# A change to a kernel

A Trainium2 kernel in Tile for eight cores. Each change is traced through the code before it is run; then its result is given, and at the end why.

## The inputs

From the reference program:

~~~python
kernel_name = 'mk_flamingo_gated_d2_seqx_r8_d6148a'
~~~

The reference program's inputs, by name, type and shape, before any split over the cores:

~~~text
x: bfloat16 [8, 128, 512]
ctx_4096: bfloat16 [8, 128, 512]
g_xattn: bfloat16 [2]
g_ffn: bfloat16 [2]
L0_xattn_Wq: bfloat16 [512, 4096]
L0_xattn_Wk: bfloat16 [512, 1024]
L0_xattn_Wv: bfloat16 [512, 1024]
L0_xattn_Wo: bfloat16 [4096, 512]
L0_xattn_q_norm_w: bfloat16 [128]
L0_xattn_k_norm_w: bfloat16 [128]
L0_ffn_w_gate: bfloat16 [1376, 512]
L0_ffn_w_up: bfloat16 [1376, 512]
L0_ffn_w_down: bfloat16 [512, 1376]
L1_ffn_router_w: bfloat16 [512, 16]
L1_ffn_router_b: bfloat16 [16]
L1_ffn_router_bias: bfloat16 [16]
L1_ffn_ew1: bfloat16 [16, 512, 128]
L1_ffn_eb1: bfloat16 [16, 128]
L1_ffn_ew2: bfloat16 [16, 512, 128]
L1_ffn_eb2: bfloat16 [16, 128]
L1_ffn_ew3: bfloat16 [16, 128, 512]
L1_ffn_eb3: bfloat16 [16, 512]
L1_ffn_sw1: bfloat16 [512, 256]
L1_ffn_sb1: bfloat16 [256]
L1_ffn_sw2: bfloat16 [512, 256]
L1_ffn_sb2: bfloat16 [256]
L1_ffn_sw3: bfloat16 [256, 512]
L1_ffn_sb3: bfloat16 [512]
~~~

## The kernel

This version passes the check below. Parts that the changes do not touch are left out, as marked.

~~~python
from concourse import bass, mybir
import concourse.tile as tile
from concourse.masks import make_identity
BF = mybir.dt.bfloat16
F32 = mybir.dt.float32
ACT = mybir.ActivationFunctionType
ALU = mybir.AluOpType
AX = mybir.AxisListType
ALL = ("core_a", "core_b", "hbm")
IPC = 172
HPC = 64
INTER = 1376
PACK = 8 * IPC + 11 * HPC
MAGIC = 12582912.0
class LTile:
    def __init__(self, rec, pool, shape, dt, name, tag, bufs, psum):
        self.rec, self.pool, self.shape, self.dt, self.name = rec, pool, list(shape), dt, name
        self.tag, self.bufs, self.psum = tag, bufs, psum
        self.ops, self.acc, self.tile, self.placed = [], [], None, False
    def __getitem__(self, idx):
        return LAp(self, (), [(0, d) for d in self.shape], list(self.shape), True)[idx]
    def get(self):
        if self.tile is None:
            self.tile = self.pool.tile(self.shape, self.dt, name=self.name, tag=self.tag, bufs=self.bufs)
        return self.tile
class LAp:
    def __init__(self, t, chain, box, shape, simple):
        self.t, self.chain, self.box, self.shp, self.simple = t, chain, box, shape, simple
    @property
    def n(self):
        r = 1
        for d in self.shp[1:]:
            r *= d
        return r
    def __getitem__(self, idx):
        if not isinstance(idx, tuple):
            idx = (idx,)
        box, shp, dims = list(self.box), [], list(self.shp)
        idx_full = idx + (slice(None),) * (len(dims) - len(idx))
        simple = self.simple
        for d, i in enumerate(idx_full):
            if isinstance(i, int):
                if self.simple:
                    box[d] = (box[d][0] + i, box[d][0] + i + 1)
                simple = False
            else:
                a, b, st = i.indices(dims[d])
                if self.simple:
                    box[d] = (box[d][0] + a, box[d][0] + b)
                if st != 1:
                    simple = False
                shp.append(len(range(a, b, st)))
        return LAp(self.t, self.chain + (("get", idx),), box, shp, simple)
    def rearrange(self, *a, **k):
        return LAp(self.t, self.chain + (("rearrange", a, k),), self.box, [self.shp[0], self.n], False)
    def unsqueeze(self, d):
        return LAp(self.t, self.chain + (("unsqueeze", (d,), {}),), self.box, self.shp[:d] + [1] + self.shp[d:], False)
    def to_broadcast(self, shape):
        return LAp(self.t, self.chain + (("to_broadcast", (shape,), {}),), self.box, list(shape), False)
    def real(self):
        x = self.t.get()
        for c in self.chain:
            x = x[c[1]] if c[0] == "get" else getattr(x, c[0])(*c[1], **c[2])
        return x
def lower(v):
    return v.real() if isinstance(v, LAp) else v
class Op:
    def __init__(self, i, eng):
        self.i, self.eng = i, eng
        self.calls, self.deps, self.tiles = [], set(), []
        self.dur, self.lat, self.out, self.prio, self.succ, self.fin = 0.0, 0.2, None, 0.0, [], None
        self.hold, self.alts, self.bump, self.chan = 0.0, [], 0.0, None
class Recorder:
    def __init__(self):
        self.ops, self.cutp, self.single, self.group, self.done = [], True, None, None, set()
    def engine(self, name, eng):
        rec = self
        class Proxy:
            def __getattr__(self, m):
                fn = getattr(eng, m)
                return lambda *a, **k: rec.add(name, m, fn, a, k)
            def cut(self):
                rec.cutp = True
        return Proxy()
    def access(self, op, ap, write):
        t = ap.t
        for o, box, w in t.acc:
            if o is op or o.i > op.i:
                continue
            if t.psum:
                hit = w or write or o.eng != op.eng or bool(o.alts)
            else:
                hit = (w or write) and all(a < d and c < b for (a, b), (c, d) in zip(box, ap.box))
            if hit:
                op.deps.add(o)
        t.acc.append((op, ap.box, write))
        if t not in op.tiles:
            op.tiles.append(t)
            t.ops.append(op)
    def new(self, eng):
        op = Op(len(self.ops), eng)
        self.ops.append(op)
        return op
    def call(self, eng, fn, reads=(), writes=(), dur=0.1, lat=0.2, after=(), hold=0.0):
        op = self.new(eng)
        op.calls.append(lambda: fn())
        for r in reads:
            self.access(op, r, False)
        for w in writes:
            self.access(op, w, True)
        op.deps.update(after)
        op.dur, op.lat, op.hold = dur, lat, hold
        self.cutp = True
        return op
    def add(self, eng, m, fn, a, k):
        out = k.get("out", a[0] if a else None)
        writes = [out] + ([k["accum_out"]] if k.get("accum_out") is not None else [])
        reads = [v for v in list(a[1:]) + [v for q, v in k.items() if q not in ("out", "accum_out")] if isinstance(v, LAp)]
        if self.single is not None:
            alt = self.single
            alt.eng = eng
            alt.calls.append(lambda: fn(*[lower(v) for v in a], **{q: lower(v) for q, v in k.items()}))
            alt.dur += self.cost(eng, m, out, reads, k, alt)
            return alt
        if self.group is not None and self.group.calls:
            op = self.group
            assert op.eng == eng
            op.calls.append(lambda: fn(*[lower(v) for v in a], **{q: lower(v) for q, v in k.items()}))
            for r in reads:
                self.access(op, r, False)
            for w in writes:
                self.access(op, w, True)
            op.dur += self.cost(eng, m, out, reads, k, op)
            return op
        prev = self.ops[-1] if self.ops else None
        if eng == "PE" and not self.cutp and prev is not None and prev.eng == "PE" and prev.out is out.t and len(prev.calls) < 16:
            op = prev
        else:
            op = self.new(eng)
            if self.group is not None:
                self.group = op
        self.cutp = False
        op.out = out.t
        op.calls.append(lambda: fn(*[lower(v) for v in a], **{q: lower(v) for q, v in k.items()}))
        for r in reads:
            self.access(op, r, False)
        for w in writes:
            self.access(op, w, True)
        op.dur += self.cost(eng, m, out, reads, k, op)
        return op
    def flex(self, *variants):
        first = len(self.ops)
        self.cutp = True
        self.group = Op(-1, None)
        variants[0]()
        self.group = None
        assert len(self.ops) == first + 1
        op = self.ops[first]
        op.alts = [(op.eng, op.dur, op.calls)]
        for v in variants[1:]:
            self.single = Op(op.i, None)
            v()
            alt, self.single = self.single, None
            op.alts.append((alt.eng, alt.dur, alt.calls))
        self.cutp = True
        return op
    def cost(self, eng, m, out, reads, k, op):
        n = max([out.n] + [r.n for r in reads]) if eng != "PE" else out.n
        ps = any(r.t.psum for r in reads)
        f32 = any(r.t.dt == F32 and r.n >= 32 for r in reads) or out.t.dt == F32
        ptr = sum(isinstance(k.get(q), LAp) for q in ("scale", "bias", "scalar", "scalar1"))
        if "dma" in m:
            op.lat = 2.1
            if eng == "Pool":
                self.npool = getattr(self, "npool", 0) + 1
                op.lat = 5.0 if self.npool <= 4 else 14.0
            size = out.n * out.shp[0] * 2
            if eng == "SP":
                return max(0.06, size / 330e3)
            return 0.53 if eng == "Pool" else 0.45
        if eng == "PE":
            return max(0.066 if m == "transpose" else 0.022, n * 0.000515)
        if eng == "Activation":
            return 0.09 + n * 0.00076 + 0.093 * (ptr + ("accum_out" in k))
        if eng == "Pool":
            if ALU.pow in (k.get("op"), k.get("op1")):
                return 0.35 + 0.16 * n
# ... lines 188 to 192 left out
    def schedule(self, dummy=None):
        ops = self.ops
        last = None
        for o in ops:
            for d in o.deps:
                d.succ.append(o)
            if o.eng == "SP":
                if last is not None:
                    o.deps.add(last)
                    last.succ.append(o)
                last = o
        for o in reversed(ops):
            o.prio = o.dur + o.hold + max([x.prio + (0.0 if x.eng == o.eng else o.lat) for x in o.succ], default=0.0)
        t = 0.0
        for o in ops:
            if o.eng == "SP":
                t += o.dur
                o.chan_end = t
        for o in ops:
            o.prio += o.bump
        free, ring, order = {}, {}, []
        left = {o: len(o.deps) for o in ops}
        ready = [o for o in ops if not left[o]]
        self.gaps = []
        def est(o, eng):
            t = free.get(eng, 0.0)
            for d in o.deps:
                same = d.eng == eng or (d.hold and eng == "SP")
                lat = (0.0 if eng in ("PE", "SP") else 0.06) if same and (d.lat < 1 or eng == "SP") else d.lat
                t = max(t, d.fin + lat)
            need = {}
            for x in o.tiles:
# ... lines 225 to 236 left out
        def options(o):
            best = None
            for a in o.alts or [(o.eng, o.dur, o.calls)]:
                t = est(o, a[0])
                if t is None:
                    return None
                if best is None or t + a[1] < best[0] + best[1][1] - 1e-9:
                    best = (t, a)
            return best
        while ready:
# ... lines 247 to 251 left out
            t0, b, alt = max((c for c in cand if c[2][0] == alt[0] and c[0] <= t0 + 0.12), key=lambda c: c[1].prio)
            b.eng, b.dur, b.calls = alt
            for x in b.tiles:
                if not x.placed:
                    x.placed = True
                    ring[x.tag].append(x)
            b.beg, b.fin = t0, t0 + b.dur
            free[b.eng] = b.fin
            if b.hold:
# ... lines 261 to 269 left out
    def fill(self, order, dummy):
        res, t, bank = [], 0.8, {}
        for o in order:
            if o.eng == "PE":
                n = int((o.beg - t - 0.2) * 0.8 / 0.066)
                for tag in ("C", "D"):
                    x = bank.get(tag)
                    if n >= 3 and (x is None or all(p in self.done and p.fin + 0.2 <= t + 0.3 for p in x.ops)):
                        res.append(dummy(n, tag))
                        break
                t = o.fin
# ... lines 281 to 283 left out
            self.done.add(o)
            res.append(o)
        return res
def input_shard_spec():
    return {
        "x": (ALL, None, None),
        "ctx_4096": (ALL, None, None),
        "L0_ffn_w_gate": (ALL, None),
        "L0_ffn_w_up": (ALL, None),
        "L0_ffn_w_down": (ALL, None),
    }
def kernel(tc, ins, outs):
    nc = tc.nc
    ins = {k: v[tuple(slice(None) for _ in v.shape)] for k, v in ins.items()}
    out = outs[0][:, :, :]
    rec = Recorder()
    V, S, G, T = (rec.engine(n, e) for n, e in (("DVE", nc.vector), ("Activation", nc.scalar), ("Pool", nc.gpsimd), ("PE", nc.tensor)))
    D = rec.engine("SP", nc.sync)
    groups = [list(range(8))]
    from contextlib import ExitStack
    with ExitStack() as st:
        cst = st.enter_context(tc.tile_pool(name="cst", bufs=1))
        wp = st.enter_context(tc.tile_pool(name="wp", bufs=1))
        ap_ = st.enter_context(tc.tile_pool(name="act", bufs=1))
        rot = st.enter_context(tc.tile_pool(name="rot", bufs=2))
        sm = st.enter_context(tc.tile_pool(name="sm", bufs=2))
        dr = st.enter_context(tc.tile_pool(name="dr", bufs=1, space=bass.MemoryType.DRAM))
        ps = st.enter_context(tc.tile_pool(name="ps", bufs=1, space=bass.MemoryType.PSUM))
        E = mybir.EngineType
        st.enter_context(tc.manual_schedule(engines={E.PE, E.Activation, E.DVE, E.SP, E.Pool}))
        class Pool:
            def __init__(self, pool, psum=False):
                self.pool, self.psum, self.k = pool, psum, 0
            def tile(self, shape, dt, name, tag=None, bufs=None):
                if tag is None:
                    self.k += 1
                    tag, bufs = f"{name}_u{self.k}", 1
                return LTile(rec, self.pool, shape, dt, name, tag, bufs or 1, self.psum)
        cst, wp, ap_, rot, sm_, ps, dr = Pool(cst), Pool(wp), Pool(ap_), Pool(rot), Pool(sm), Pool(ps, True), Pool(dr)
        class sm:
            @staticmethod
            def tile(shape, dt, name, bufs=None):
                n = 1
                for d in shape[1:]:
                    n *= d
                return sm_.tile(shape, dt, name, tag=f"s{n}_{dt}", bufs=16 if n <= 4 else 6)
        def pA(shape, dt=F32, name="pA"):
            return ps.tile(shape, dt, name=name, tag="A", bufs=4)
        def pB(shape, dt=F32, name="pB"):
            return ps.tile(shape, dt, name=name, tag="B", bufs=2)
        def pC(shape, dt=F32, name="pC"):
            return ps.tile(shape, dt, name=name, tag="C", bufs=1)
        def pD(shape, dt=F32, name="pD"):
            return ps.tile(shape, dt, name=name, tag="D", bufs=1)
# ... lines 338 to 344 left out
        def rt(shape, dt, name):
            tag, bufs = ring_of[name]
            return rot.tile(shape, dt, name=name, tag=tag, bufs=bufs)
        r1k = r2k = rt
        x_sb = ap_.tile([128, 512], BF, name="x_sb")
        ctx_sb = ap_.tile([128, 512], BF, name="ctx_sb")
        D.dma_start(out=ctx_sb[:], in_=ins["ctx_4096"].rearrange("o t d -> (o t) d"))
        S.dma_start(out=x_sb[:], in_=ins["x"].rearrange("o t d -> (o t) d"))
        warm_t = cst.tile([128, 2], F32, name="warm_t")
        V.memset(warm_t[:], 0.0)
        S.activation(out=warm_t[:, 1:2], in_=warm_t[:, 0:1], func=ACT.Exp).bump = 200.0
        ident = cst.tile([128, 128], BF, name="ident")
        rec.call("Pool", lambda: make_identity(nc, ident[:].real()), writes=[ident[:]], dur=0.6)
        def dummy(n, tag):
            op = Op(-1, "PE")
            def go():
                p = ps.pool.tile([128, 128], F32, name="pwarm", tag=tag, bufs=1)
                for _ in range(n):
                    nc.tensor.matmul(p[:], lhsT=ident[:].real(), rhs=ident[:].real(), start=True, stop=True)
            op.calls.append(go)
            return op
        fst_gu = ap_.tile([128, 2, 2, 512], BF, name="fst_gu", tag="stg0")
        fst_d = ap_.tile([64, INTER], BF, name="fst_d", tag="inter")
        Wq, Wk, Wv = ins["L0_xattn_Wq"], ins["L0_xattn_Wk"], ins["L0_xattn_Wv"]
        hold = {}
        def load_w4(t, src):
            hold["wq"] = nc.sync.dma_start(out=t[:].real(), in_=src.rearrange("(c p) n -> p c n", p=128))
        def w4(src, name):
            t = wp.tile([128, 4, 512], BF, name=name, tag="w4k", bufs=12)
            d = rec.call("SP", lambda: load_w4(t, src), writes=[t[:]], dur=1.59, lat=2.1)
            return t, d
        wk_sb, wv_sb, wq_sb = [None] * 2, [None] * 2, [None] * 8
        def lq(g):
            wq_sb[g], d = w4(Wq[:, g * 512:(g + 1) * 512], f"wq{g}")
            return d
        t = wp.tile([128, 4, 512], BF, name="wk0", tag="w4k", bufs=12)
# ... lines 381 to 398 left out
        for i in range(8):
            t = wp.tile([128, 4, 512], BF, name=f"wo{i}", tag=f"wo{i}", bufs=1)
            wo_op.append(D.dma_start(out=t[:], in_=Wo[i * 512:(i + 1) * 512, :].rearrange("(c p) n -> p c n", p=128)))
            wo_sb.append(t)
        ones = cst.tile([128, 1], BF, name="ones")
        V.memset(ones[:], 1.0)
        ones_row = cst.tile([1, 128], BF, name="ones_row")
        V.memset(ones_row[:], 1.0)
        g17 = cst.tile([32, 128], BF, name="g17")
        V.memset(g17[:], 1.0)
        gx = cst.tile([128, 2], BF, name="gx")
        gf = cst.tile([128, 2], BF, name="gf")
        qn = cst.tile([128, 1], BF, name="qn")
        kn = cst.tile([128, 1], BF, name="kn")
        G.dma_start(out=qn[:], in_=ins["L0_xattn_q_norm_w"].rearrange("(p o) -> p o", o=1))
        G.dma_start(out=kn[:], in_=ins["L0_xattn_k_norm_w"].rearrange("(p o) -> p o", o=1))
        wqk = cst.tile([128, 1], F32, name="wqk")
        tg = cst.tile([128, 4], F32, name="tg")
        t128 = cst.tile([128, 1], F32, name="t128")
        def transpose4(src, strided=False, name="tp"):
            T.cut()
            p = pB([128, 4, 128], BF, name=name)
            for c in range(4):
                s = src[:, c::4] if strided else src[:, c * 128:(c + 1) * 128]
                T.transpose(p[:, c, :], s, ident[:])
            return p
        negh = cst.tile([128, 4], F32, name="negh")
        G.memset(negh[:], -0.5)
        def rsqrt(dst, src, scale, e):
            w = src.shp[1]
            t = sm.tile([128, 4], F32, name="rsq_t")
            add = lambda E: E.tensor_scalar(out=t[:, 0:w], in0=src, scalar1=e / scale, scalar2=None, op0=ALU.add)
            if src.t.psum:
                add(V)
            else:
                rec.flex(lambda: add(V), lambda: add(G))
            G.tensor_tensor(out=dst, in0=t[:, 0:w], in1=negh[:, 0:w], op=ALU.pow)
        def stats(src, n=128):
            st_ = sm.tile([128, 6], F32, name="ln_st")
            V.bn_stats(out=st_[0:n], in_=src)
            mv = sm.tile([128, 2], F32, name="ln_mv")
            V.bn_aggr(out=mv[0:n], in_=st_[0:n])
            return mv
        def rstd_of(mv):
            rs = sm.tile([128, 1], F32, name="ln_rs")
            rsqrt(rs[:], mv[:, 1:2], 1.0, 1e-5)
            return rs
        def layernorm(src):
            mv = stats(src)
            rs = rstd_of(mv)
            xn = r1k([128, 512], BF, "ln_xn")
            V.tensor_scalar(out=xn[:], in0=src, scalar1=mv[:, 0:1], scalar2=rs[:], op0=ALU.subtract, op1=ALU.mult)
            return xn
        kvT = ap_.tile([128, 4, 256], BF, name="kvT")
        ccT = ap_.tile([128, 4, 128], BF, name="ccT")
# ... lines 454 to 458 left out
        v_sb = ap_.tile([128, 2, 1024], BF, name="v_sb")
        kT = [ap_.tile([128, 4, 256], BF, name=f"kT{i}") for i in range(2)]
        kvst = {}
        def kv_mm(half, which, t):
            T.cut()
            w = (wk_sb if which == "k" else wv_sb)[half]
            dst = pA([128, 512], name="p" + which)
            kvst[half, which, t] = dst
            for c in range(4):
                if (half, which, t, c) == (0, "k", 0, 2):
                    T.cut()
                T.matmul(dst[:], lhsT=kvT[:, c, t * 128:(t + 1) * 128], rhs=w[:, c, :], start=(c == 0), stop=(c == 3))
        def k_norm(half, t):
            pk = kvst[half, "k", t]
            k_sb = r1k([128, 512], BF, "k_sb")
            rec.flex(lambda: V.tensor_copy(out=k_sb[:], in_=pk[:]), lambda: S.copy(out=k_sb[:], in_=pk[:]))
            ksq = r1k([128, 512], BF, "ksq")
            kms = sm.tile([128, 4], F32, name="kms")
            for h in range(4):
                kh = k_sb[:, h * 128:(h + 1) * 128]
                V.scalar_tensor_tensor(out=ksq[:, h * 128:(h + 1) * 128], in0=kh, scalar=1.0, in1=kh, op0=ALU.mult, op1=ALU.mult, accum_out=kms[:, h:h + 1])
            rk = sm.tile([128, 4], F32, name="rk", bufs=3)
            rsqrt(rk[:], kms[:], 1.0 / 128, 1e-6)
            kvst[half, t] = (k_sb, rk)
        def k_dk(half, t):
            k_sb, rk = kvst[half, t]
            dk = r1k([128, 4, 128], BF, "dk")
            kvst[half, t] = (k_sb, dk)
            for h in range(4):
                V.tensor_scalar(out=dk[:, h, :], in0=ident[:], scalar1=rk[:, h:h + 1], scalar2=None, op0=ALU.mult)
            kvst[half, t] = (k_sb, dk)
        def v_ev(half, t):
            rec.flex(lambda: V.tensor_copy(out=v_sb[:, t, half * 512:(half + 1) * 512], in_=kvst[half, "v", t][:]), lambda: S.copy(out=v_sb[:, t, half * 512:(half + 1) * 512], in_=kvst[half, "v", t][:]))
        def k_tr(half, ts=(0, 1)):
            T.cut()
            for t in ts:
                k_sb, dk = kvst[half, t]
                pkt = pB([128, 4, 128], name="pkt")
                for h in range(4):
                    T.matmul(pkt[:, h, :], lhsT=k_sb[:, h * 128:(h + 1) * 128], rhs=dk[:, h, :], start=True, stop=True)
                dst = kT[half][:, :, t * 128:(t + 1) * 128]
                rec.flex(lambda: V.tensor_scalar(out=dst, in0=pkt[:], scalar1=wqk[:], scalar2=None, op0=ALU.mult),
                         lambda: S.activation(out=dst, in_=pkt[:], func=ACT.Copy, scale=wqk[:]))
        rq = ap_.tile([128, 32], F32, name="rq")
        psq, Ps, PTs, oTs, pss_, sums_, po_, qs_, qTs, nb_ = {}, {}, {}, {}, {}, {}, {}, {}, {}, {}
        py = [None]
        pq_ = {}
        def Q(g):
            T.cut()
            pq = pB([128, 4, 128], name="pq")
            for h in range(4):
                for c in range(4):
                    T.matmul(pq[:, h, :], lhsT=wq_sb[g][:, c, h * 128:(h + 1) * 128], rhs=kvT[:, c, 128:256], start=(c == 0), stop=(c == 3))
            pq_[g] = pq
        def QE(g):
            qT = ap_.tile([128, 4, 128], BF, name="qT", tag="qT", bufs=4)
            rec.flex(lambda: V.tensor_copy(out=qT[:], in_=pq_[g][:]), lambda: S.copy(out=qT[:], in_=pq_[g][:]))
            qTs[g] = qT
        def QS(g):
            qsq = r1k([128, 4, 128], BF, "qsq")
            q_ = qTs[g]
            rec.flex(lambda: V.tensor_tensor(out=qsq[:], in0=q_[:], in1=q_[:], op=ALU.mult),
                     lambda: S.activation(out=qsq[:], in_=q_[:], func=ACT.Square),
                     lambda: G.tensor_tensor(out=qsq[:], in0=q_[:], in1=q_[:], op=ALU.mult))
            qs_[g] = qsq
        def QM(g):
            pm = pC([128, 4], name="pqm")
            for h in range(4):
                T.matmul(pm[:, h:h + 1], lhsT=qs_[g][:, h, :], rhs=ones[:], start=True, stop=True)
            psq[g] = pm
        def QR(g):
            rsqrt(rq[:, g * 4:g * 4 + 4], psq[g][:], 1.0, 128e-6)
        def SC(g):
            T.cut()
            for j in range(2):
                pss = pA([128, 2, 256], name="psc")
                for h in range(2):
                    T.matmul(pss[:, h, :], lhsT=qTs[g][:, 2 * j + h, :], rhs=kT[g // 4][:, g % 4, :], start=True, stop=True)
                pss_[g, j] = pss
        def MX(g):
            for j in range(2):
                nmx = sm.tile([128, 2], F32, name="nmx", bufs=4)
                V.tensor_reduce(out=nmx[:], in_=pss_[g, j][:], axis=AX.X, op=ALU.max, negate=True)
                nb = sm.tile([128, 2], F32, name="nb", bufs=6)
                V.tensor_tensor(out=nb[:], in0=nmx[:], in1=rq[:, g * 4 + 2 * j:g * 4 + 2 * j + 2], op=ALU.mult)
                nb_[g, j] = nb
        def EX(g, j):
            if j == 0:
                Ps[g] = r2k([128, 4, 256], BF, "P")
                sums_[g] = sm.tile([128, 4], F32, name="sums", bufs=3)
            for h in range(2):
                hh = 2 * j + h
                S.activation(out=Ps[g][:, hh, :], in_=pss_[g, j][:, h, :], func=ACT.Exp, bias=nb_[g, j][:, h:h + 1],
                             scale=rq[:, g * 4 + hh:g * 4 + hh + 1], accum_out=sums_[g][:, hh:hh + 1])
        def NRM(g, fast=False):
            rs = sm.tile([128, 4], F32, name="rsum")
            V.reciprocal(out=rs[:], in_=sums_[g][:])
            P = Ps[g]
            def on_v():
                for h in range(4):
                    V.tensor_scalar(out=P[:, h, :], in0=P[:, h, :], scalar1=rs[:, h:h + 1], scalar2=None, op0=ALU.mult)
            rec.flex(on_v, lambda: G.tensor_tensor(out=P[:], in0=P[:], in1=rs[:].unsqueeze(2).to_broadcast([128, 4, 256]), op=ALU.mult))
        def PTR(g):
            T.cut()
            PT = r2k([128, 2, 512], BF, "PT")
# ... lines 564 to 579 left out
        def PV(g, eng="v"):
            T.cut()
            po = pC([128, 4, 128], name="po")
            for t in range(2):
                T.matmul(po[:].rearrange("p h q -> p (h q)"), lhsT=v_sb[:, t, g * 128:(g + 1) * 128], rhs=PTs[g][:, t, :], start=(t == 0), stop=(t == 1))
            oT = ap_.tile([128, 4, 128], BF, name="oT", tag="oT", bufs=8)
            rec.flex(lambda: V.tensor_copy(out=oT[:], in_=po[:]), lambda: S.copy(out=oT[:], in_=po[:]))
            oTs[g] = oT
        def WO(g):
            T.cut()
            if g == 0:
                py[0] = pD([128, 512], name="py_attn")
            for h in range(4):
                o = T.matmul(py[0][:], lhsT=oTs[g][:, h, :], rhs=wo_sb[g][:, h, :], start=(g == 0 and h == 0), stop=(g == 7 and h == 3))
                if g == 0:
                    o.deps.update(x for x in mine.ops if not x.hold)
        mine = ap_.tile([128, PACK], BF, name="mine")
        V.memset(mine[:, 8 * IPC + 10 * HPC:], 0.0)
        fsum = cst.tile([128, 4], F32, name="fsum")
        fneg = cst.tile([128, 4], F32, name="fneg")
        def ffn_sum(m):
            for b, n in ((0, 128), (1, IPC - 128)):
                k = 2 * m + b
                j = r1k([128, 512], BF, "fjunk")
                S.activation(out=j[0:n, :], in_=fst_gu[0:n, m, b, :], func=ACT.Identity, accum_out=fsum[0:n, k:k + 1])
        def ffn_sub(m):
            for b, n in ((0, 128), (1, IPC - 128)):
                k = 2 * m + b
                V.tensor_scalar(out=fneg[0:n, k:k + 1], in0=fsum[0:n, k:k + 1], scalar1=-1.0 / 512, scalar2=None, op0=ALU.mult)
                V.tensor_scalar(out=fst_gu[0:n, m, b, :], in0=fst_gu[0:n, m, b, :], scalar1=fneg[0:n, k:k + 1], scalar2=None, op0=ALU.add)
# ... lines 610 to 623 left out
        gath = ap_.tile([128, 8, PACK], BF, name="gath")
        p = transpose4(xn[:], name="tpx")
        rec.flex(lambda: V.tensor_copy(out=kvT[:, :, 128:256], in_=p[:]), lambda: S.copy(out=kvT[:, :, 128:256], in_=p[:]))
        V.scalar_tensor_tensor(out=wqk[:], in0=qn[:], scalar=128.0 ** 0.5, in1=kn[:], op0=ALU.mult, op1=ALU.mult)
        def enter(name, outs, sems):
            cm = tc.collective(replica_groups=groups, shared_outs=[o[:].real() for o in outs], sems=sems)
            hold[name] = (cm, cm.__enter__())
        def send(name, i, dst, src, leave):
            cm, cc = hold[name]
            inc = cc.remote_dma_broadcast_einops(dst[:].real(), src[:].real(), remote_sem=cc.sems[i], repeat="R p f -> S p R f")
            hold["trig"] = cc.last_trigger.ins.name
            cc.wait_inc(cc.sems[i], inc, acquire=[dst[:].real()])
            if leave:
                cm.__exit__(None, None, None)
        rec.call("Pool", lambda: enter("g", [gath], 1), writes=[gath[:]], dur=0.2, after=[ident.ops[0]]).bump = 100.0
        def tanhs():
            S.activation(out=tg[:, 0:2], in_=gx[:], func=ACT.Tanh).deps.add(hold["qr6"])
            S.activation(out=tg[:, 2:4], in_=gf[:], func=ACT.Tanh).deps.add(hold["qr6"])
            V.tensor_scalar(out=t128[:], in0=tg[:, 2:3], scalar1=128.0, scalar2=None, op0=ALU.mult)
        def cct():
            mvc = stats(ctx_sb[:])
            ctc = r1k([128, 512], BF, "ctc")
            V.tensor_scalar(out=ctc[:], in0=ctx_sb[:], scalar1=mvc[:, 0:1], scalar2=None, op0=ALU.subtract)
            p = transpose4(ctc[:], name="tpcc")
            sc = 128.0 ** -0.5
            rec.flex(lambda: V.tensor_scalar(out=ccT[:], in0=p[:], scalar1=sc, scalar2=None, op0=ALU.mult),
                     lambda: S.activation(out=ccT[:], in_=p[:], func=ACT.Copy, scale=sc))
        def kv_half(half):
            for t in range(2):
                kv_mm(half, "k", t)
                k_norm(half, t)
                k_dk(half, t)
                k_tr(half, (t,))
            for t in range(2):
                kv_mm(half, "v", t)
                v_ev(half, t)
# ... lines 660 to 663 left out
        ffn_tr(2)
        trig0 = (lambda: rec.call("Pool", lambda: send("g", 0, gath, mine, True), reads=[mine[:]], writes=[gath[:]], dur=0.3, lat=1.5, after=[hold["qr4"]], hold=11.8))
        kv_half(0)
        for g in range(8):
# ... lines 668 to 674 left out
            if g == 7:
                hold["qr6"] = rec.ops[-1]
            if g == 7:
                hold["qr4"] = rec.ops[-1]
# ... lines 679 to 688 left out
        rw = cst.tile([128, 4, 16], BF, name="rw")
        G.dma_start(out=rw[:], in_=ins["L1_ffn_router_w"].rearrange("(p c) n -> p c n", c=4)).deps.add(hold["qr6"])
        rb = cst.tile([1, 16], BF, name="rb")
        G.dma_start(out=rb[:], in_=ins["L1_ffn_router_b"].unsqueeze(0)).deps.add(hold["qr6"])
        rbias = cst.tile([128, 16], BF, name="rbias")
        G.dma_start(out=rbias[:], in_=ins["L1_ffn_router_bias"].partition_broadcast(128)).deps.add(hold["qr6"])
        bst = cst.tile([18, 2, 128], BF, name="bst")
        G.dma_start(out=bst[0:16, 0, :], in_=ins["L1_ffn_eb1"][:, :]).deps.add(hold["qr6"])
        G.dma_start(out=bst[16:18, 0, :], in_=ins["L1_ffn_sb1"].rearrange("(b n) -> b n", b=2)).deps.add(hold["qr6"])
        tanhs()
        S.activation(out=warm_t[:, 1:2], in_=sums_[7][:, 3:4], func=ACT.Silu)
        cct()
        def moe_consts():
            b12 = cst.tile([128, 2, 18], F32, name="b12")
            pb = pC([128, 2, 18], BF, name="pb")
            for m in range(2):
                T.transpose(pb[:, m, :], bst[:, m, :], ident[0:18, 0:18]).deps.add(pdn[0].ops[0])
            rec.flex(lambda: V.tensor_copy(out=b12[:], in_=pb[:]), lambda: S.copy(out=b12[:], in_=pb[:]))
            ramp_i = cst.tile([128, 16], mybir.dt.int32, name="ramp_i")
            G.iota(ramp_i[:], pattern=[[1, 16]], base=0, channel_multiplier=0)
            ramp = cst.tile([128, 16], F32, name="ramp")
            V.tensor_scalar(out=ramp[:], in0=ramp_i[:], scalar1=-(2.0 ** -20), scalar2=None, op0=ALU.mult)
            hold["c"] = (b12, ramp)
        x1b = r1k([128, 512], BF, "x1b")
        V.scalar_tensor_tensor(out=x1b[:], in0=py[0][:], scalar=tg[:, 0:1], in1=x_sb[:], op0=ALU.mult, op1=ALU.add)
        mv1 = stats(x1b[:])
        rs1 = rstd_of(mv1)
        hold["rs1"] = rec.ops[-1]
        G.dma_start(out=bst[0:16, 1, :], in_=ins["L1_ffn_eb2"][:, :]).deps.add(hold["rs1"])
        G.dma_start(out=bst[16:18, 1, :], in_=ins["L1_ffn_sb2"].rearrange("(b n) -> b n", b=2)).deps.add(hold["rs1"])
        b3 = cst.tile([17, 512], BF, name="b3")
        G.dma_start(out=b3[0:16, :], in_=ins["L1_ffn_eb3"][:, :]).deps.add(hold["rs1"])
        G.dma_start(out=b3[16:17, :], in_=ins["L1_ffn_sb3"].unsqueeze(0)).deps.add(hold["rs1"])
        rs1g = sm.tile([128, 1], F32, name="rs1g")
        V.tensor_scalar(out=rs1g[:], in0=rs1[:], scalar1=1.0 / 128, scalar2=None, op0=ALU.mult)
        x1 = ap_.tile([128, 512], F32, name="x1", tag="x1")
        ew = {}
        for e4 in range(4):
            for nm in ("L1_ffn_ew1", "L1_ffn_ew2"):
                t = wp.tile([128, 4, 512], BF, name=f"{nm}_{e4}", tag="w4k", bufs=12)
                src = ins[nm][e4 * 4:(e4 + 1) * 4].rearrange("e (p c) n -> p e (c n)", p=128)
                ew[nm, e4] = t
                if e4 == 0 and nm == "L1_ffn_ew1":
                    def first(t=t, src=src):
                        d = nc.sync.dma_start(out=t[:].real(), in_=src)
                        tc.add_manual_dep(d.ins, hold["trig"], mybir.DependencyInfo(mybir.DependencyClass.Sync, mybir.DependencyReason.DATA), reason="after the gather starts")
                    rec.call("SP", first, writes=[t[:]], dur=1.59, lat=2.1, after=[trig])
                else:
                    D.dma_start(out=t[:], in_=src)
            t = wp.tile([128, 4, 512], BF, name=f"ew3_{e4}", tag="w4k", bufs=12)
            D.dma_start(out=t[:], in_=ins["L1_ffn_ew3"][e4 * 4:(e4 + 1) * 4].rearrange("e p n -> p e n"))
            ew["L1_ffn_ew3", e4] = t
        sw = {}
        for nm in ("L1_ffn_sw1", "L1_ffn_sw2"):
            t = wp.tile([128, 4, 256], BF, name=nm)
            D.dma_start(out=t[:], in_=ins[nm].rearrange("(p c) n -> p c n", c=4))
            sw[nm] = t
        sw3 = wp.tile([128, 2, 512], BF, name="sw3")
# ... lines 747 to 750 left out
        V.scalar_tensor_tensor(out=x1[:], in0=py[0][:], scalar=tg[:, 0:1], in1=x_sb[:], op0=ALU.mult, op1=ALU.add)
        x1l = ap_.tile([128, 512], BF, name="x1l")
        rec.flex(lambda: V.tensor_tensor(out=x1l[:], in0=x1[:], in1=x1b[:], op=ALU.subtract), lambda: G.tensor_tensor(out=x1l[:], in0=x1[:], in1=x1b[:], op=ALU.subtract))
        tI = cst.tile([128, 128], BF, name="tI")
        rec.flex(lambda: V.tensor_scalar(out=tI[:], in0=ident[:], scalar1=t128[:], scalar2=None, op0=ALU.mult),
                 lambda: S.activation(out=tI[:], in_=ident[:], func=ACT.Copy, scale=t128[:])).deps.add(hold["rs1"])
        inter = ap_.tile([128, INTER], BF, name="inter", tag="inter")
        intT = ap_.tile([128, 11, 128], BF, name="intT")
# ... lines 759 to 761 left out
        def GU(g4):
            T.cut()
            r0, r1 = chunks[g4]
            pgu = [pA([128, (r1 - r0) * IPC], name="pgate"), pA([128, (r1 - r0) * IPC], name="pup")]
            for m in range(2):
                for c in range(4):
                    T.matmul(pgu[m][:].rearrange("p (r i) -> p r i", r=r1 - r0),
                             lhsT=xT[:, c, :], rhs=gath[:, r0:r1, (m * 4 + c) * IPC:(m * 4 + c + 1) * IPC],
                             start=(c == 0), stop=(c == 3))
            pgus[g4] = pgu
        def IN(g4):
# ... lines 773 to 782 left out
            E = (V, V, V, V, V)[g4]
# ... lines 784 to 786 left out
        def m_rng(g4):
            m0, m1 = (r * IPC // 128 for r in chunks[g4])
            return m0, m1 if g4 < len(chunks) - 1 else 11
# ... lines 790 to 798 left out
            if m1 < 11:
                rec.flex(lambda: V.tensor_copy(out=intT[:, m0:m1, :], in_=pit[:, 0:n, :]), lambda: S.copy(out=intT[:, m0:m1, :], in_=pit[:, 0:n, :]))
            else:
                rec.flex(lambda: V.tensor_copy(out=intT[:, m0:10, :], in_=pit[:, 0:n - 1, :]), lambda: S.copy(out=intT[:, m0:10, :], in_=pit[:, 0:n - 1, :]))
                rec.flex(lambda: V.tensor_copy(out=intT[0:96, 10, :], in_=pit[0:96, n - 1, :]), lambda: S.copy(out=intT[0:96, 10, :], in_=pit[0:96, n - 1, :]))
        def DN(g4):
            m0, m1 = m_rng(g4)
            for h in range(2):
                T.cut()
                for mm in range(m0, m1):
                    k = 128 if mm < 10 else 96
                    T.matmul(pdn[h][:].rearrange("p (r i) -> p r i", r=4), lhsT=intT[0:k, mm, :],
                             rhs=gath[0:k, h * 4:h * 4 + 4, 8 * IPC + mm * HPC:8 * IPC + (mm + 1) * HPC], start=(mm == 0), stop=(mm == 10))
        for g4 in range(len(chunks)):
            GU(g4)
            IN(g4)
            IT(g4)
            DN(g4)
        late = [o for o in rec.ops if o.tiles and o.out is not None and o.out.name in ("pup", "pit") and o.eng == "PE"]
        pX = pA([128, 512], name="pX")
        T.cut()
        T.matmul(pX[:], lhsT=ident[:], rhs=x1b[:], start=True, stop=False).deps.update(late)
        T.matmul(pX[:], lhsT=ident[:], rhs=x1l[:], start=False, stop=False)
        moe_consts()
        b12, ramp = hold["c"]
        dsg = r2k([128, 512], F32, "dsg")
        dcl = r2k([128, 512], F32, "dcl")
        for h in (1, 0):
            S.activation(out=dsg[:, h * 256:h * 256 + 256], in_=pdn[h][:], func=ACT.Sign)
        S.activation(out=warm_t[:, 1:2], in_=dsg[:, 0:1], func=ACT.Exp)
        for h in (0, 1):
            V.tensor_scalar(out=dcl[:, h * 256:h * 256 + 256], in0=pdn[h][:], scalar1=-1.0, scalar2=127.0 / 128, op0=ALU.max, op1=ALU.min)
        dz = r2k([128, 512], F32, "dz")
        V.scalar_tensor_tensor(out=dz[:], in0=dsg[:], scalar=-(0.5 - 2.0 ** -16) / 128, in1=dcl[:], op0=ALU.mult, op1=ALU.add)
        dn = r1k([128, 512], BF, "x2b")
        V.tensor_scalar(out=dn[:], in0=dz[:], scalar1=MAGIC / 128, scalar2=MAGIC / 128, op0=ALU.add, op1=ALU.subtract)
        T.cut()
        T.matmul(pX[:], lhsT=tI[:], rhs=dn[:], start=False, stop=True).bump = 20.0
        T.cut()
        ptx = pB([128, 4, 128], name="ptx")
        for c in range(4):
            T.matmul(ptx[:, c, :], lhsT=x1b[:, c * 128:(c + 1) * 128], rhs=ident[:], start=True, stop=False)
            T.matmul(ptx[:, c, :], lhsT=dn[:, c * 128:(c + 1) * 128], rhs=tI[:], start=False, stop=True)
        p = ptx
        T.cut()
        pX3 = pA([128, 512], name="pX3")
        T.matmul(pX3[:], lhsT=ident[:], rhs=x1b[:], start=True, stop=False).deps.update(late)
        T.matmul(pX3[:], lhsT=ident[:], rhs=x1l[:], start=False, stop=False)
        T.matmul(pX3[:], lhsT=tI[:], rhs=dn[:], start=False, stop=False)
        mv2 = stats(pX[:])
        rs2 = rstd_of(mv2)
        xT = r1k([128, 4, 128], BF, "xT")
        rec.flex(lambda: V.tensor_copy(out=xT[:], in_=p[:]), lambda: S.copy(out=xT[:], in_=p[:]))
        psim = pC([128, 128], name="psim")
        for c in range(4):
            T.matmul(psim[:], lhsT=xT[:, c, :], rhs=ccT[:, c, :], start=(c == 0), stop=(c == 3))
        nm1 = sm.tile([128, 1], F32, name="nm1")
        V.tensor_reduce(out=nm1[:], in_=psim[:], axis=AX.X, op=ALU.max, negate=True)
        nb1 = sm.tile([128, 1], F32, name="nb1")
        V.tensor_tensor(out=nb1[:], in0=nm1[:], in1=rs2[:], op=ALU.mult)
        P1 = r1k([128, 128], F32, "P1")
        s1 = sm.tile([128, 1], F32, name="s1")
        S.activation(out=P1[:], in_=psim[:], func=ACT.Exp, bias=nb1[:], scale=rs2[:], accum_out=s1[:])
        r1 = sm.tile([128, 1], F32, name="r1")
        V.reciprocal(out=r1[:], in_=s1[:])
        P1b = r1k([128, 128], BF, "P1b")
        V.tensor_scalar(out=P1b[:], in0=P1[:], scalar1=r1[:], scalar2=tg[:, 1:2], op0=ALU.mult, op1=ALU.mult)
        T.cut()
        T.matmul(pX3[:], lhsT=P1b[:], rhs=ctx_sb[:], start=False, stop=True)
        x3 = ap_.tile([128, 512], F32, name="x3", tag="x1")
        xn = layernorm(pX3[:])
        rec.flex(lambda: V.tensor_copy(out=x3[:], in_=pX3[:]), lambda: S.copy(out=x3[:], in_=pX3[:]))
        p = transpose4(xn[:], strided=True, name="tpm")
        xT = r1k([128, 4, 128], BF, "xT")
        rec.flex(lambda: V.tensor_copy(out=xT[:], in_=p[:]), lambda: S.copy(out=xT[:], in_=p[:]))
        pl = pC([128, 16], name="pl")
        for c in range(4):
            T.matmul(pl[:], lhsT=xT[:, c, :], rhs=rw[:, c, :], start=(c == 0), stop=False)
        T.matmul(pl[:], lhsT=ones_row[:], rhs=rb[:], start=False, stop=True)
        lm = sm.tile([128, 1], F32, name="lm")
        V.tensor_reduce(out=lm[:], in_=pl[:], axis=AX.X, op=ALU.max, negate=True)
        le = sm.tile([128, 16], F32, name="le")
        ls = sm.tile([128, 1], F32, name="ls")
        S.activation(out=le[:], in_=pl[:], func=ACT.Exp, bias=lm[:], scale=1.0, accum_out=ls[:])
        S.activation(out=warm_t[:, 1:2], in_=ls[:], func=ACT.Silu)
        lr = sm.tile([128, 1], F32, name="lr")
        V.reciprocal(out=lr[:], in_=ls[:])
        sco = sm.tile([128, 16], F32, name="sco")
        V.scalar_tensor_tensor(out=sco[:], in0=le[:], scalar=lr[:], in1=rbias[:], op0=ALU.mult, op1=ALU.add)
        key = sm.tile([128, 4, 4], F32, name="key")
        V.tensor_tensor(out=key[:].rearrange("p g e -> p (g e)"), in0=sco[:], in1=ramp[:], op=ALU.add)
        gm = sm.tile([128, 8], F32, name="gm")
        V.memset(gm[:], -1e30)
        V.tensor_reduce(out=gm[:, 0:4], in_=key[:], axis=AX.X, op=ALU.max)
        gt = sm.tile([128, 8], F32, name="gt")
        V.max(out=gt[:], in_=gm[:])
        kp = sm.tile([128, 4], F32, name="kp")
        V.tensor_scalar(out=kp[:], in0=gm[:, 0:4], scalar1=gt[:, 1:2], scalar2=None, op0=ALU.is_ge)
        pen = sm.tile([128, 4], F32, name="pen")
        V.tensor_scalar(out=pen[:], in0=kp[:], scalar1=1e30, scalar2=1e30, op0=ALU.mult, op1=ALU.subtract)
        mk = sm.tile([128, 4, 4], F32, name="mk")
        V.tensor_tensor(out=mk[:], in0=key[:], in1=pen[:].unsqueeze(2).to_broadcast([128, 4, 4]), op=ALU.add)
        et = sm.tile([128, 8], F32, name="et")
        V.max(out=et[:], in_=mk[:].rearrange("p g e -> p (g e)"))
        gate = sm.tile([128, 16], BF, name="gate")
        V.scalar_tensor_tensor(out=gate[:], in0=mk[:].rearrange("p g e -> p (g e)"), scalar=et[:, 1:2], in1=sco[:], op0=ALU.is_ge, op1=ALU.mult)
        def gate_t():
            pg = pC([16, 128], BF, name="pgt")
            T.transpose(pg[:], gate[:], ident[:])
            rec.flex(lambda: V.tensor_copy(out=g17[0:16, :], in_=pg[:]), lambda: S.copy(out=g17[0:16, :], in_=pg[:]))
        hall = ap_.tile([128, 18, 128], BF, name="hall", tag="oT2")
        def HM(e4):
            T.cut()
            ne = 2 if e4 == "s" else 4
            b0 = 16 if e4 == "s" else e4 * 4
            ph = [pA([128, 4, 128], name="ph1"), pA([128, 4, 128], name="ph2")]
            for m, nm in enumerate(("1", "2")):
                for e in range(ne):
                    for c in range(4):
                        if e4 == "s":
                            w = sw["L1_ffn_sw" + nm][:, c, e * 128:(e + 1) * 128]
                        else:
                            w = ew["L1_ffn_ew" + nm, e4][:, e, c * 128:(c + 1) * 128]
                        T.matmul(ph[m][:, e, :], lhsT=w, rhs=xT[:, c, :], start=(c == 0), stop=(c == 3))
            sl = r1k([128, 4, 128], BF, "msl")
            if e4 in (1, 2):
                up = r1k([128, 4, 128], BF, "mhg")
                for e in range(ne):
                    S.activation(out=sl[:, e, :], in_=ph[0][:, e, :], func=ACT.Silu, bias=b12[:, 0, b0 + e:b0 + e + 1], scale=1.0)
                for e in range(ne):
                    S.activation(out=up[:, e, :], in_=ph[1][:, e, :], func=ACT.Identity, bias=b12[:, 1, b0 + e:b0 + e + 1], scale=1.0)
                V.tensor_tensor(out=hall[:, b0:b0 + 4, :], in0=up[:], in1=sl[:], op=ALU.mult)
                return
            for e in range(ne):
                bi = b0 + e
                S.activation(out=sl[:, e, :], in_=ph[0][:, e, :], func=ACT.Silu, bias=b12[:, 0, bi:bi + 1], scale=1.0)
                V.scalar_tensor_tensor(out=hall[:, bi, :], in0=ph[1][:, e, :], scalar=b12[:, 1, bi:bi + 1], in1=sl[:, e, :], op0=ALU.add, op1=ALU.mult)
        gd = dr.tile([16, 128], BF, name="gd")
        gB = wp.tile([128, 16, 128], BF, name="gB", tag="wo0", bufs=1)
        def gate_store():
            nc.gpsimd.dma_start(out=gd[:].real(), in_=g17[0:16, :].real())
        def gate_load(i):
            nc.sync.dma_start(out=gB[:, i * 8:i * 8 + 8, :].real().rearrange("p e t -> p (e t)"),
                              in_=gd[i * 8:i * 8 + 8, :].real().rearrange("e t -> (e t)").partition_broadcast(128))
        def GM(e4):
            he = hall[:, e4 * 4:e4 * 4 + 4, :]
            V.tensor_tensor(out=he, in0=he, in1=gB[:, e4 * 4:e4 * 4 + 4, :], op=ALU.mult)
        pyh = [pD([128, 256], name="pym0"), pC([128, 256], name="pym1")]
        def YM(e4, h):
            T.cut()
            c = slice(h * 256, h * 256 + 256)
            k = len(rec.ops)
            if e4 == "s":
                for e in range(2):
                    T.matmul(pyh[h][:], lhsT=hall[:, 16 + e, :], rhs=sw3[:, e, c], start=False, stop=(e == 1))
            else:
                for e in range(4):
                    T.matmul(pyh[h][:], lhsT=hall[:, e4 * 4 + e, :], rhs=ew["L1_ffn_ew3", e4][:, e, c], start=False, stop=False)
            for o in rec.ops[k:]:
                o.bump = 4.0 * (1 - h)
        gate_t()
        rec.call("Pool", gate_store, reads=[g17[0:16, :]], writes=[gd[:]], dur=0.53, lat=2.1)
        for i in range(2):
            rec.call("SP", lambda i=i: gate_load(i), reads=[gd[i * 8:i * 8 + 8, :]], writes=[gB[:, i * 8:i * 8 + 8, :]], dur=0.8, lat=2.1)
        for e4 in (0, 1, 2, 3, "s"):
            k = len(rec.ops)
            HM(e4)
            for o in rec.ops[k:]:
                o.bump = -12.0 if e4 == "s" else -2.0 * e4
        for h in range(2):
            T.cut()
            T.matmul(pyh[h][:], lhsT=g17[0:17, :], rhs=b3[:, h * 256:h * 256 + 256], start=True, stop=False)
        for e4 in range(4):
            GM(e4)
        res = [ap_.tile([128, 256], BF, name=f"res{h}") for h in range(2)]
        for h in range(2):
            for e4 in (0, 1, 2, 3, "s"):
                YM(e4, h)
            c = slice(h * 256, h * 256 + 256)
            V.scalar_tensor_tensor(out=res[h][:], in0=pyh[h][:], scalar=tg[:, 3:4], in1=x3[:, c], op0=ALU.mult, op1=ALU.add)
        every = [ap_.tile([128, 8, 256], BF, name=f"every{h}", tag=f"stg{h}") for h in range(2)]
        outv = out.rearrange("r p f -> p r f")
        rec.call("Pool", lambda: enter("o", every, 2), writes=[every[0][:], every[1][:]], dur=0.3, after=[pdn[0].ops[0]])
        def store(h):
            nc.sync.dma_start(out=outv[:, :, h * 256:h * 256 + 256], in_=every[h][:].real())
        for h in range(2):
            rec.call("Pool", lambda h=h: send("o", h, every[h], res[h], h == 1), reads=[res[h][:]], writes=[every[h][:]], dur=0.6, lat=2.5)
            rec.call("SP", lambda h=h: store(h), reads=[every[h][:]], dur=1.6)
        for o in rec.schedule(dummy):
            for c in o.calls:
                c()
~~~

## The check

Each version is built for the chip and then run in the instruction-level simulator with its race detector on. The run must end, and the outputs must be finite and agree with the reference within bounds. A version can fail by a data race, a semaphore race, a deadlock, NaN or inf, wrong values, a read of memory that it has not written, or a refusal by the build. The simulator fills memory that was never written with NaN and refuses most reads of bytes that still belong to an earlier tile. Tile gives a tile its slot at its first write; tiles of one tag take their slots in the order in which the code first writes them, while other ready work may be reordered; a deadlock over slots is found when the kernel is built.

## Change 1, to the kernel above

~~~diff
--- before.py
+++ after.py
@@ -1,5 +1,6 @@
 from concourse import bass, mybir
 import concourse.tile as tile
+from concourse.libnrt import PhysicalAddress, get_dma_mask_from_physical, logical_to_physical_core_id
 from concourse.masks import make_identity
 BF = mybir.dt.bfloat16
 F32 = mybir.dt.float32
@@ -976,14 +977,35 @@
                 YM(e4, h)
             c = slice(h * 256, h * 256 + 256)
             V.scalar_tensor_tensor(out=res[h][:], in0=pyh[h][:], scalar=tg[:, 3:4], in1=x3[:, c], op0=ALU.mult, op1=ALU.add)
-        every = [ap_.tile([128, 8, 256], BF, name=f"every{h}", tag=f"stg{h}") for h in range(2)]
+        every = [ap_.tile([128, 7, 256], BF, name=f"every{h}", tag=f"stg{h}") for h in range(2)]
         outv = out.rearrange("r p f -> p r f")
         rec.call("Pool", lambda: enter("o", every, 2), writes=[every[0][:], every[1][:]], dur=0.3, after=[pdn[0].ops[0]])
-        def store(h):
-            nc.sync.dma_start(out=outv[:, :, h * 256:h * 256 + 256], in_=every[h][:].real())
+        def to_rank0(h):
+            cm, cc = hold["o"]
+            dst, src = every[h][:].real(), res[h][:].real()
+            if h == 0:
+                cc.wait_entry_barrier(synchronizes=[dst, every[1][:].real()])
+            for arm in tc.SwitchCoreId([mybir.EngineType.Pool], n=256):
+                r, node = arm.logical % 8, arm.node_id_4
+                phys = [logical_to_physical_core_id(arm.logical - r + i, node) for i in range(8)]
+                masks = [get_dma_mask_from_physical(p, phys[0]) for p in phys]
+                if r:
+                    pa = PhysicalAddress.from_phys(phys[0], node_id=node)
+                    cc.remote_dma(dst[:, r - 1, :], src, remote_sem=cc.sems[h], pid=pa.pnc, routing_id=pa.rid, dma_engine_mask=masks[r])
+                else:
+                    cc.wait_inc(cc.sems[h], sum(m.bit_count() for m in masks[1:]), acquire=[dst])
+            if h == 1:
+                cm.__exit__(None, None, None)
+        def store(h, own):
+            c = slice(h * 256, h * 256 + 256)
+            if own:
+                nc.sync.dma_start(out=outv[:, 0, c], in_=res[h][:].real())
+            else:
+                nc.sync.dma_start(out=outv[:, 1:8, c], in_=every[h][:].real())
         for h in range(2):
-            rec.call("Pool", lambda h=h: send("o", h, every[h], res[h], h == 1), reads=[res[h][:]], writes=[every[h][:]], dur=0.6, lat=2.5)
-            rec.call("SP", lambda h=h: store(h), reads=[every[h][:]], dur=1.6)
+            rec.call("Pool", lambda h=h: to_rank0(h), reads=[res[h][:]], writes=[every[h][:]], dur=0.4, lat=1.6)
+            rec.call("SP", lambda h=h: store(h, True), reads=[res[h][:]], dur=0.2)
+            rec.call("SP", lambda h=h: store(h, False), reads=[every[h][:]], dur=1.4)
         for o in rec.schedule(dummy):
             for c in o.calls:
                 c()
~~~

### Trace

1. The diff in order.
   - Hunk 1 imports three names from `concourse.libnrt`. It touches no buffer.
   - Hunk 2 shrinks `every[h]` from `[128, 8, 256]` to `[128, 7, 256]` BF, tags `stg0` and `stg1`.
   - Next, `send("o", ...)` becomes `to_rank0(h)`: a switch over core ids on Pool, one `remote_dma` on ranks 1 to 7, one `wait_inc` on rank 0, and semaphores `cc.sems[0]` and `cc.sems[1]`.
   - Then `store(h)` becomes two stores. One writes `outv[:, 0, c]` from `res[h]`, the other `outv[:, 1:8, c]` from `every[h]`.
   - Last, the op list gets one Pool op and two SP ops per half.

2. Shapes and bytes. `every[h]` is 7 * 256 * 2 = 3584 bytes per partition, where it was 4096. `fst_gu`, also under `stg0`, is 2 * 2 * 512 * 2 = 4096 bytes, so slot `stg0` does not grow and `stg1` can only shrink or stay. No space question arises.

3. Indices of the sender. For r = 1 the target is `dst[:, 0, :]`, for r = 4 `dst[:, 3, :]`, for r = 7 `dst[:, 6, :]`. Each is `[128, 256]`, as is `src = res[h]`. The seven slices are disjoint and fill the whole tile on rank 0. In `store`, `outv[:, 1:8, c]` is `[128, 7, 256]` and matches `every[h]`, with block r - 1 going to output row r. `outv[:, 0, c]` is `[128, 256]` and takes rank 0's own `res[h]`. The column range is computed inside `store` from its own h, so the late-bound outer `c` does no harm. On rank 0 the layout is right.

4. Does rank 0 wait for the right count? The line is `cc.wait_inc(cc.sems[h], sum(m.bit_count() for m in masks[1:]), acquire=[dst])`. Each sender passes `dma_engine_mask=masks[r]`, built by the same `get_dma_mask_from_physical(p, phys[0])`, so the receiver's sum is over the same masks as the seven sends. The Trainium skill's DMA page says that each participating engine's last descriptor posts a +1, so one increment per mask bit is a plausible unit. It does not state how a remote DMA with a mask counts, and the helper's body is not printed. Each half has its own semaphore (`enter("o", every, 2)` gives two), so half 1's early increments cannot fill half 0's count. Nothing printed contradicts the count.

5. Is the destination free on rank 0 when a peer writes? `every[0]` inherits `stg0` from `fst_gu`. The entry op lists both `every` tiles as writes, after `pdn[0].ops[0]`, and `cc.wait_entry_barrier(synchronizes=[dst, every[1][:].real()])` precedes the first send. It runs for h = 0 only, but names both tiles, and the h = 1 op comes later: both Pool ops write-depend on the entry op, while the printed list does not directly tie h = 1 after h = 0. Their `every` tiles differ and their `res` tiles differ. Half 0's `YM` ops carry a bump of 4.0 against 0 for half 1, and `res[0]` is recorded first, so half 0 is meant to be ready first. The scheduler is partly left out, so that order is not certain, though the old `leave` at h == 1 rested on it too. No fault is established here.

6. Who reads `res[h]`? The remote send reads it on ranks 1 to 7, and the added SP store reads it on all ranks. Two reads do not conflict, and nothing rewrites `res`. The writer is the DVE op `V.scalar_tensor_tensor(out=res[h][:], ...)`, recorded as a write, so both readers depend on it. This closes.

7. Now the second store. `rec.call("SP", lambda h=h: store(h, False), reads=[every[h][:]], ...)` is outside the switch. So every core, not rank 0 alone, issues `nc.sync.dma_start(out=outv[:, 1:8, c], in_=every[h][:].real())`. The question is who writes `every[h]` on ranks 1 to 7.

8. Trace rank 1, half 0. The arm has r = 1, so the true branch runs: `phys[0]` is the only target, `pa.pnc` and `pa.rid` name rank 0, and the bytes land in rank 0's `every[0][:, 0, :]`. The `else` branch is skipped, so there is no wait and no acquire. No arm on any rank names `phys[1]` as destination. Rank 2 sends to `phys[0]`, and so do ranks 4 and 7. No memset, copy or local DMA of `every` is printed either. The `rec.call` entry `writes=[every[h][:]]` is only the recorder's bookkeeping and moves no bytes. The removed `send` wrote every rank's tile, because its broadcast used `repeat="R p f -> S p R f"`. The replacement has no counterpart on ranks 1 to 7.

9. What does rank 1's store then read? For h = 0 the slot `stg0` was earlier `fst_gu`: `ffn_sub` writes `fst_gu[0:n, m, b, :]` in place. The 3584 bytes of `every[0]` lie in the 4096 bytes of that slot, so they hold another tile's data or were never filled by this tile. For h = 1 the only printed holder of `stg1` is `every[1]`. If a left-out line puts another tile there, those bytes are stale in the same way, and if not, they are NaN. In both cases the DMA reads seven blocks that nothing wrote under the name `every`.

10. Could a rank other than 0 be excused? The store has no rank test, so the access itself takes place on seven cores. Whether the check compares the output of all cores or only of rank 0 is not printed. The design plainly assumes that rank 0's output alone counts, since ranks 1 to 7 would also put their own `res[h]` in row 0. That assumption could save the values but not the read: the check refuses most reads of bytes still belonging to an earlier tile. Doubt remains over whether the tracker treats the collective's `shared_outs`, or the traced remote write in the other arms, as having handed these bytes to the new tile.

11. Remaining places, briefly. Operand legality: `src` and `dst` are BF SBUF on DMA, with no PSUM operand. Pool waits only inside rank 0's arm, and seven senders feed it, so no cyclic wait shows. The first SP store is ordered by `reads=[res[h][:]]`. On rank 0 the second store follows the Pool op with `acquire=[dst]`, so it reads landed data. `hold["trig"]` is no longer set for "o", but its only printed reader was bound to the earlier gather.

12. Weighing. On rank 0 the path looks sound: slices, counts and ordering agree. On ranks 1 to 7 the store of `every[h]` reads a tile that no rank fills there, on every schedule, and half 0 lies over the old `fst_gu` bytes. That is met at the first such store, before any comparison of outputs. NaN in an output, or wrong values, would follow only if the read were let through, and a pass is possible if the tracker accepts the read and only rank 0's result is judged. The forecast is a refused read of memory that was never written or still holds another tile's data.

Verdict before the run: it reads memory that it has not written, or goes out of bounds (chance of passing: 27 in 100).

### Result

The version read memory that it had not written, or went out of bounds.

~~~text
concourse.bass_interp.WorkerFailure: Worker process crashed during simulation: 2 (exit code 1), 5 (exit code 1)
Worker 2 raised RuntimeError: Attempt to read data for sbuf tensor every0_1304 (id: 235) accessed memory that's potentially conflicting with
- fst_gu_231 (line 25, id: 36)
(The other workers' errors are in this exception's `raised`, and on stderr.)
~~~

## Trying a fix

Steps 7 to 9 found this. The message names workers 2 and 5; worker 2 reads every0_1304 (id: 235) over fst_gu_231 (id: 36), the `stg0` pair of step 9. The other errors are not printed. The read of `every[h]` must happen on rank 0 only, so it goes into that arm, behind `wait_inc`.

~~~diff
--- before.py
+++ after.py
@@ -995,16 +995,13 @@
                 else:
                     cc.wait_inc(cc.sems[h], sum(m.bit_count() for m in masks[1:]), acquire=[dst])
+                    nc.gpsimd.dma_start(out=outv[:, 1:8, h * 256:h * 256 + 256], in_=dst)
             if h == 1:
                 cm.__exit__(None, None, None)
-        def store(h, own):
+        def store(h):
             c = slice(h * 256, h * 256 + 256)
-            if own:
-                nc.sync.dma_start(out=outv[:, 0, c], in_=res[h][:].real())
-            else:
-                nc.sync.dma_start(out=outv[:, 1:8, c], in_=every[h][:].real())
+            nc.sync.dma_start(out=outv[:, 0, c], in_=res[h][:].real())
         for h in range(2):
             rec.call("Pool", lambda h=h: to_rank0(h), reads=[res[h][:]], writes=[every[h][:]], dur=0.4, lat=1.6)
-            rec.call("SP", lambda h=h: store(h, True), reads=[res[h][:]], dur=0.2)
-            rec.call("SP", lambda h=h: store(h, False), reads=[every[h][:]], dur=1.4)
+            rec.call("SP", lambda h=h: store(h), reads=[res[h][:]], dur=0.2)
         for o in rec.schedule(dummy):
             for c in o.calls:
~~~

Ranks 1 to 7 no longer read `every[h]`, and on rank 0 the Pool DMA inside the arm waits for that arm's announced count. No peer waits for rank 0 after the entry barrier, so no cycle appears. Two risks remain: the mask count may prove wrong, and rows 1 to 7 stay unwritten on the other ranks, which fails if their outputs are judged. A pass is somewhat more likely than not. Chance of passing: 62 in 100.

The patched version passed the check.

The pass confirms that rank 0's reads of both halves are legal behind the arm's count, and that rows 1 to 7 elsewhere are not held to the reference; the patched version was not run on a chip. The patch cures the fault. It gives up issuing these stores from SP: on rank 0 each store now waits on the Pool queue for its half's count, and whatever Pool work comes behind it waits too. That half 0 comes first rests on the left-out lines of the scheduler. Ranks 1 to 7 leave rows 1 to 7 unwritten.

## Why change 1 failed

The rule that decides the case comes from the check: most reads of bytes that still belong to an earlier tile are refused, this DMA's among them, and the recorder's `writes=[every[h][:]]` moves no data. Before the change `send` broadcast into the tile on all cores, so the store without a rank test was legal on each of them. The refusal is the simulator's. By the code alone, ranks 1 to 7 would store leftovers in rows 1 to 7.

The trace in hindsight. The forecast was right. Step 8 decided it, and step 9's 3584 of 4096 bytes recounts correctly; half 1 is not shown by the message.

Step 11 is false in "Pool waits only inside rank 0's arm". In the failing version `cc.wait_inc` by default executes nothing and holds no engine; rank 0's later reads of `every[h]` wait, and a dependent after the join waits for the largest count over the arms. In the patched version the reader is inside the arm and waits for that arm's count.

Step 4's count rested on helpers not printed; the patched version keeps that line and passes. Step 5's Pool order rested on the left-out scheduler. Step 10's doubt, whether the shared output or other arms' writes hand over the bytes, is settled: they do not on worker 2. Its other doubt is settled too: the patched version writes no rows 1 to 7 on ranks 1 to 7 and passes.

To carry over. When an all-rank broadcast becomes a send to one rank, check that each later unconditional read of the receive buffer has a writer on the ranks that no longer receive, above all where the buffer reuses another tile's tag.
